# A change to a kernel

A Trainium2 kernel in Tile for eight cores. Each change is traced through the code before it is run; then its result is given, and at the end why.

## The inputs

From the reference program:

~~~python
kernel_name = 'mk_hybrid_d1_jaxref_r8_64d692'
~~~

The reference program's inputs, by name, type and shape, before any split over the cores:

~~~text
L0_attn_a_x: bfloat16 [16, 256, 128]
L0_attn_a_wq: bfloat16 [128, 128]
L0_attn_a_bq: bfloat16 [128]
L0_attn_a_wk: bfloat16 [128, 128]
L0_attn_a_bk: bfloat16 [128]
L0_attn_a_wv: bfloat16 [128, 128]
L0_attn_a_bv: bfloat16 [128]
L0_attn_a_wo: bfloat16 [128, 128]
L0_attn_a_bo: bfloat16 [128]
L0_attn_b_W_qkv: bfloat16 [128, 384]
L0_attn_b_b_qkv: bfloat16 [384]
L0_attn_b_W_proj: bfloat16 [128, 128]
L0_attn_b_b_proj: bfloat16 [128]
L0_ffn_Wr: bfloat16 [128, 8]
L0_ffn_Wg: bfloat16 [8, 128, 512]
L0_ffn_Wu: bfloat16 [8, 128, 512]
L0_ffn_Wd: bfloat16 [8, 512, 128]
~~~

## The kernel

This version passes the check below. Parts that the changes do not touch are left out, as marked.

~~~python
import math
import numpy as np
import ml_dtypes
from contextlib import ExitStack
from concourse import mybir
import concourse.bass as bass
import concourse.tile as tile
F32 = mybir.dt.float32
BF = mybir.dt.bfloat16
ALU = mybir.AluOpType
ACTF = mybir.ActivationFunctionType
AX = mybir.AxisListType
ALL = ("core_a", "core_b", "hbm")
DEPTH_SCALE = 1.0 / math.sqrt(12)
SAFE = 60.0
# ... lines 16 to 20 left out
def kernel(tc, ins, outs):
# ... lines 22 to 24 left out
    V, S, T, G = nc.vector, nc.scalar, nc.tensor, nc.gpsimd
    st = ExitStack()
    with st:
        cst = st.enter_context(tc.tile_pool(name="cst", bufs=1))
        wk = st.enter_context(tc.tile_pool(name="wk", bufs=2))
        ps = st.enter_context(tc.tile_pool(name="ps", bufs=1, space=bass.MemoryType.PSUM))
        def psum(shape, dt, tag, name):
            return ps.tile(shape, dt, tag=tag, bufs={"s": 4, "po": 1, "m": 2, "y": 1}[tag], name=name)
        def after(a, b):
            tc.add_manual_dep(a.ins, b.ins.name,
                              mybir.DependencyInfo(mybir.DependencyClass.NoSync, mybir.DependencyReason.DATA),
                              reason="order")
        x_nat = cst.tile([128, 4, 128], BF, name="x_nat")
        wA = cst.tile([128, 4, 128], BF, name="wA")
        bqk = cst.tile([128, 6], BF, name="bqk")
        bbc = cst.tile([128, 4, 128], BF, name="bbc")
        kk = np.arange(128)
        tri = (kk[:, None] <= kk[None, :]).astype(np.float32)
        mr = np.stack([kk // 8 % 4 == r for r in range(4)] + [kk // 32 == g for g in range(4)], axis=1)
        c_bf = np.concatenate([
            np.eye(128), mr, kk[:, None] // 8 == kk[None, :] // 8, tri, tri, np.ones((128, 128)),
            np.tile(np.arange(1, 129)[None, :], (128, 1)), (tri - 1.0) * 30000.0, (tri - 1.0) * 30000.0,
        ], axis=1).astype(ml_dtypes.bfloat16)
        c_bd = nc.inline_tensor(c_bf, name="c_bf")
        cb = cst.tile([128, 1032], BF, name="cb")
        ident = cb[:, 0:128]
        triU = cb[:, 264:392]
        tri2 = cb[:, 264:520]
        onesm = cb[:, 520:648]
        iota = cb[:, 648:776]
        neg2 = cb[:, 776:1032]
        def xload(b):
            nc.sync.dma_start(x_nat[:, 2 * b:2 * b + 2, :], x_in[b, :, :].rearrange("(t p) c -> p t c", p=128))
        def bload(i, ap):
            nc.sync.dma_start(bbc[:, i, :], ap.rearrange("(o c) -> o c", o=1).to_broadcast([128, 128]))
# ... lines 60 to 72 stand in the diff
        nc.sync.dma_start(wA[:, 3, :], ins["L0_attn_a_wo"][:, :])
        x_prm = cst.tile([128, 2, 256], BF, name="x_prm")
        nc.sync.dma_start(x_prm[:], x_in[:, :, :].rearrange("b (p u) c -> p b (u c)", u=2))
        bload(1, ins["L0_attn_a_bo"][:])
        cload(4, ins["L0_attn_a_bo"][:])
        wg = cst.tile([128, 8, 512], BF, name="wg")
        wu = cst.tile([128, 8, 512], BF, name="wu")
        wd = cst.tile([128, 8, 4, 128], BF, name="wd")
        for e in range(8):
            nc.sync.dma_start(wg[:, e, :], ins["L0_ffn_Wg"][e, :, :])
            nc.sync.dma_start(wu[:, e, :], ins["L0_ffn_Wu"][e, :, :])
            nc.sync.dma_start(wd[:, e, :, :], ins["L0_ffn_Wd"][e, :, :].rearrange("(p j) c -> p j c", j=4))
        wB = cst.tile([128, 384], BF, name="wB")
        nc.sync.dma_start(wB[:], ins["L0_attn_b_W_qkv"][:, :])
        wp = cst.tile([128, 128], BF, name="wp")
        nc.sync.dma_start(wp[:], ins["L0_attn_b_W_proj"][:, :])
        bqkvb = ins["L0_attn_b_b_qkv"]
        nc.sync.dma_start(bqk[:, 2:4], bqkvb[0:256].rearrange("(i c) -> c i", c=128))
# ... lines 91 to 98 stand in the diff
        mhalf = cst.tile([128, 4], F32, name="mhalf")
        PTs = [cst.tile([128, 16, 512], BF, name="PT%d" % b) for b in range(2)]
        qgz = cst.tile([128, 4, 256], BF, name="qgz")
        G.memset(qgz[:], 0.0)
        pzs = []
        for i in range(9):
            pz = psum([128, 512], F32, "s", "pz")
            T.matmul(pz[:], dumi[:, 0:128], dumi[:], start=True, stop=True)
        onesf = cst.tile([1, 128], F32, name="onesf")
        onesc = cst.tile([128, 1], F32, name="onesc")
        vaug = cst.tile([128, 4, 16, 9], BF, name="vaug")
        okf = cst.tile([128, 16], F32, name="okf")
        okt = okf[:, 8:16]
        resb = cst.tile([128, 2, 256], F32, name="resb")
        res = cst.tile([128, 2, 256], F32, name="res")
        cf = cst.tile([128, 264], F32, name="cf")
        mskf = cf[:, 128:132]
        mskg = cf[:, 132:136]
        identf = cf[:, 0:128]
        blkf = cf[:, 136:264]
        bqs = cst.tile([128, 1], F32, name="bqs")
        def early_consts():
            V.memset(mhalf[:], -0.5)
            V.memset(PTs[0][:, :, 0:128], 0.0)
            V.memset(onesf[:], 1.0)
            V.memset(onesc[:], 1.0)
            V.memset(vaug[:, :, :, 8:9], 1.0)
            V.memset(okf[:], 1.0)
        def mid_consts():
            V.tensor_copy(cf[:], cb[:, 0:264])
            V.tensor_scalar(bqs[:], bqk[:, 0:1], 1.0 / math.sqrt(8.0), None, ALU.mult)
        bqb = cst.tile([128, 1], F32, name="bqb")
# ... lines 131 to 136 stand in the diff
                pc = psum([128, 8], F32, "m", "pc")
                T.matmul(pc[:], onesm, wr[:], start=True, stop=True)
                V.scalar_tensor_tensor(wrc[:], pc[:], -1.0 / 128.0, wr[:], ALU.mult, ALU.add)
            pt = psum([128, 128], BF, "m", "ptw")
# ... lines 141 to 200 stand in the diff
            T.matmul(pq[:, 0, :], Wq, xT[:], start=True, stop=True)
# ... lines 202 to 217 stand in the diff
                    rows = slice(32 * g, 32 * g + 32)
# ... lines 219 to 256 stand in the diff
            V.tensor_copy(fs[:, 1:2], pb[:, 0:1])
            V.tensor_scalar(okf[:, 4 + b:5 + b], pb[:, 1:2], SAFE * SAFE, fs[:, 1:2], ALU.mult, ALU.is_ge)
            yield
        def xlog(b, kind):
# ... lines 261 to 267 stand in the diff
            px = psum([128, 3, 8], F32, "m", "pxl")
            for u in range(2):
                lh = xT[:].rearrange("c (p u) -> c u p", u=2)[:, u, :] if kind == "a" else xT[:, u * 128:(u + 1) * 128]
                T.matmul(px[:, u, :], lh, wr[:], start=True, stop=True)
            T.matmul(px[:, 2, :], bqk[:, i:i + 1].to_broadcast([128, 128]), wrc[:], start=True, stop=True)
# ... lines 273 to 406 stand in the diff
                    T.matmul(pg[:, e:e + 1], GG[:, t, e, :], cw[:, t, e:e + 1], start=(t == 0), stop=(t == 1))
            V.tensor_scalar(gt[:], pg[:], 0.5 * DEPTH_SCALE, None, ALU.mult)
            yield
            for hf in range(2):
                es = slice(4 * hf, 4 * hf + 4)
                pS = psum([128, 4, 2, 128], BF, "m", "pS")
                for e in range(4):
                    for t in range(2):
                        T.transpose(pS[:, e, t, :], GG[:, t, 4 * hf + e, :], ident)
                S.copy(ST[:, es, :], pS[:].rearrange("p e t c -> p e (t c)"))
                yield
            mx = wk.tile([128, 4], F32, tag="mxp", name="mxp")
            V.tensor_reduce(mx[:, 0:1], pm[:], AX.XY, ALU.max)
            V.tensor_reduce(mx[:, 1:3].unsqueeze(2), sel[:], AX.X, ALU.add)
            V.tensor_tensor(mx[:, 3:4], mx[:, 1:2], mx[:, 2:3], ALU.max)
            k = (2 if fi == 0 else 6) + b
# ... lines 423 to 524 stand in the diff
            ng = [sl.tile([128, 128], BF, name="ng%d" % i) for i in range(2)]
            V.tensor_scalar(ng[0][:], triU, 1.0, -NEG, ALU.subtract, ALU.mult)
            V.tensor_tensor(ng[1][:], triU, ident, ALU.subtract)
            V.tensor_scalar(ng[1][:], ng[1][:], 1.0, -NEG, ALU.subtract, ALU.mult)
            nm = [sl.tile([128, 2, 128], BF, name="nm%d" % i) for i in range(2)]
            for i in range(2):
                V.memset(nm[i][:], 0.0)
            big8 = sl.tile([128, 4, 8], F32, name="big8")
            V.memset(big8[:], 3.0e38)
            def ln(bt):
                n = len(bt)
                st6 = sl.tile([128, n, 6], F32, name="s_st6")
                mv = sl.tile([128, n, 2], F32, name="s_mv")
                for i, t in enumerate(bt):
                    V.bn_stats(st6[:, i, :], rv[:, t, :])
                for i, t in enumerate(bt):
                    V.bn_aggr(mv[:, i, :], st6[:, i, :])
                ve = sl.tile([128, n], F32, name="s_ve")
                V.tensor_scalar_add(ve[:], mv[:, :, 1], 1e-5)
                rs = sl.tile([128, n], F32, name="s_rs")
                G.tensor_tensor(rs[:], ve[:], mhalf[:, 0:n], ALU.pow)
                xn = sl.tile([128, n, 128], BF, name="s_xn")
                for i, t in enumerate(bt):
                    V.tensor_scalar(xn[:, i, :], rv[:, t, :], mv[:, i, 0:1], rs[:, i:i + 1], ALU.subtract, ALU.mult)
                pt = psum([128, n, 128], BF, "m", "s_pt")
                for i in range(n):
                    T.transpose(pt[:, i, :], xn[:, i, :], ident)
                xT = sl.tile([128, n * 128], BF, name="s_xT")
                V.tensor_copy(xT[:], pt[:].rearrange("p n c -> p (n c)"))
                return xT
            def attn(b, kind):
                bt = [2 * b, 2 * b + 1]
                xT = ln(bt)
                if kind == "a":
                    Wq, Wk, Wv, Wout = (wA[:, i, :] for i in range(4))
                    i0 = 0
                else:
                    Wq, Wk, Wv, Wout = wB[:, 0:128], wB[:, 128:256], wB[:, 256:384], wp[:]
                    i0 = 2
                bq, bk = bqk[:, i0:i0 + 1], bqk[:, i0 + 1:i0 + 2]
                bv, bo = bbc[:, i0, :], bbc[:, i0 + 1, :]
                pq = psum([128, 2, 256], F32, "m", "s_pq")
                T.matmul(pq[:, 0, :], Wq, xT[:], start=True, stop=True)
                T.matmul(pq[:, 1, :], Wk, xT[:], start=True, stop=True)
                kf = sl.tile([128, 256], BF, name="s_kf")
                V.tensor_scalar(kf[:], pq[:, 1, :], bk, None, ALU.add)
                k4 = sl.tile([128, 4, 256], BF, name="s_k4")
                for r in range(4):
                    V.tensor_scalar(k4[:, r, :], kf[:], mskf[:, r:r + 1], None, ALU.mult)
                qT = sl.tile([128, 256], BF, name="s_qT")
                q32 = sl.tile([128, 256], F32, name="s_q32")
                V.tensor_scalar(q32[:], pq[:, 0, :], bq, None, ALU.add)
                if kind == "a":
                    V.tensor_scalar(qT[:], q32[:], 1.0 / math.sqrt(8.0), None, ALU.mult)
                else:
                    sq = sl.tile([128, 256], F32, name="s_sq")
                    fr = sl.tile([128, 2], F32, name="s_fr")
                    V.tensor_tensor_reduce(sq[:], q32[:], q32[:], 1.0, 0.0, ALU.mult, ALU.add, fr[:, 0:1])
                    V.tensor_reduce(fr[:, 1:2], xT[:], AX.X, ALU.add, apply_absolute_value=True)
                    pf = psum([128, 512], F32, "m", "s_pf")
                    T.matmul(pf[:, 0:1], blkf, fr[:, 0:1], start=True, stop=True)
                    T.matmul(pf[0:1, 128:256], fr[:, 1:2], identf, start=True, stop=True)
                    im = sl.tile([1, 2], F32, name="s_im")
                    V.reduce_max(im[:, 0:1], pf[0:1, 128:256], axis=AX.X)
                    V.tensor_scalar(im[:, 1:2], im[:, 0:1], im[:, 0:1], 0.25, ALU.mult, ALU.mult)
                    T.matmul(pf[:, 256:257], onesf[:], im[:, 1:2], start=True, stop=True)
                    fs = sl.tile([128, 3], F32, name="s_fs")
                    V.tensor_copy(fs[:, 0:1], pf[:, 0:1])
                    V.tensor_scalar(fs[:, 1:2], pf[:, 256:257], fs[:, 0:1], None, ALU.mult)
                    G.tensor_tensor(fs[:, 2:3], fs[:, 1:2], mhalf[:, 0:1], ALU.pow)
                    V.tensor_scalar(qT[:], q32[:], fs[:, 2:3], None, ALU.mult)
                pv = psum([128, 2, 128], F32, "m", "s_pv")
                for i in range(2):
                    T.matmul(pv[:, i, :], xT[:, i * 128:(i + 1) * 128], Wv, start=True, stop=True)
# ... lines 599 to 601 left out
                for h in range(16):
                    g, r = h // 4, h % 4
                    rows = slice(32 * g, 32 * g + 32)
                    p1 = psum([128, 2, 2, 128], F32, "s", "s_p1")
# ... lines 606 to 623 left out
                PT = PTs[b]
                for h in range(16):
                    g, r = h // 4, h % 4
                    rows = slice(32 * g, 32 * g + 32)
                    p2 = psum([128, 2, 2, 128], F32, "s", "s_p2")
                    hs = ident[:, h:h + 1].to_broadcast([128, 128])
                    for kt in range(2):
                        for qt in range(2):
                            qs = slice(qt * 128, (qt + 1) * 128)
# ... lines 633 to 639 left out
                po = psum([128, 2, 16, 9], F32, "po", "s_po")
# ... lines 641 to 652 left out
                aT = sl.tile([128, 2, 128], BF, name="s_aT")
                V.tensor_copy(aT[:], pa[:])
                pr = psum([128, 2, 128], F32, "m", "s_pr")
# ... lines 656 to 659 left out
            def ffn(dst):
                bt = [0, 1, 2, 3]
                xT = ln(bt)
                pl = psum([128, 4, 8], F32, "m", "s_pl")
                for t in bt:
                    T.matmul(pl[:, t, :], xT[:, t * 128:(t + 1) * 128], wr[:], start=True, stop=True)
                lg = sl.tile([128, 4, 8], F32, name="s_lg")
                V.tensor_copy(lg[:], pl[:])
                t8 = sl.tile([128, 4, 8], F32, name="s_t8")
# ... lines 669 to 674 left out
                sel = sl.tile([128, 4, 8], F32, name="s_sel")
                V.tensor_tensor(sel[:], lr[:], lg[:], ALU.not_equal)
                ld = sl.tile([128, 4, 8], F32, name="s_ld")
                V.tensor_tensor(ld[:], lg[:], t8[:, :, 0:1].to_broadcast([128, 4, 8]), ALU.subtract)
                ex = sl.tile([128, 4, 8], F32, name="s_ex")
                S.activation(ex[:], ld[:], ACTF.Exp)
                V.tensor_tensor(ex[:], ex[:], sel[:], ALU.mult)
                sm = sl.tile([128, 8], F32, name="s_sm")
# ... lines 683 to 686 left out
                py = psum([128, 4, 128], F32, "y", "s_py")
                for e in range(8):
# ... lines 689 to 693 left out
                    for j in range(4):
                        pg = psum([128, 512], F32, "s", "s_pg")
# ... lines 696 to 719 left out
        with tc.If(okr < OKMIN, preferred_fallthrough_block=False):
            with tc.tile_pool(name="sl", bufs=1) as sl:
                slow_path(sl)
        every = cst.tile([128, 8, 512], BF, name="every")
        with tc.collective(replica_groups=[list(range(8))], shared_outs=[every[:]], sems=1) as cc:
            (recv,) = cc.sems
            cc.remote_dma_broadcast_einops(every[:], mine[:].rearrange("p b c -> p (b c)"), remote_sem=recv, repeat="R p f -> S p R f")
# ... lines 727 to 729 left out
~~~

## The check

Each version is built for the chip and then run in the instruction-level simulator with its race detector on. The run must end, and the outputs must be finite and agree with the reference within bounds. A version can fail by a data race, a semaphore race, a deadlock, NaN or inf, wrong values, a read of memory that it has not written, or a refusal by the build. The simulator fills memory that was never written with NaN and refuses most reads of bytes that still belong to an earlier tile. Tile gives a tile its slot at its first write; tiles of one tag take their slots in the order in which the code first writes them, while other ready work may be reordered; a deadlock over slots is found when the kernel is built.

## Change 1, to the kernel above

~~~diff
--- before.py
+++ after.py
@@ -60,13 +60,13 @@
         def cload(i, ap):
             nc.sync.dma_start(bqk[:, i:i + 1], ap.rearrange("(c o) -> c o", o=1))
         xload(0)
+        xload(1)
         nc.scalar.dma_start(cb[:], c_bd[:, :])
         nc.sync.dma_start(wA[:, 1, :], ins["L0_attn_a_wk"][:, :])
         nc.scalar.dma_start(wA[:, 0, :], ins["L0_attn_a_wq"][:, :])
         cload(0, ins["L0_attn_a_bq"][:])
         nc.scalar.dma_start(wA[:, 2, :], ins["L0_attn_a_wv"][:, :])
         cload(1, ins["L0_attn_a_bk"][:])
-        xload(1)
         bload(0, ins["L0_attn_a_bv"][:])
         wr = cst.tile([128, 8], BF, name="wr")
         nc.sync.dma_start(wr[:], ins["L0_ffn_Wr"][:, :])
@@ -91,8 +91,9 @@
         bload(2, bqkvb[256:384])
         bload(3, ins["L0_attn_b_b_proj"][:])
         cload(5, ins["L0_attn_b_b_proj"][:])
+        man = tc.manual_schedule(engines={mybir.EngineType.PE, mybir.EngineType.Activation, mybir.EngineType.DVE})
+        man.__enter__()
         dumi = cst.tile([128, 512], BF, name="dumi")
-        DVE = mybir.EngineType.DVE
         V.memset(dumi[:], 0.0)
         dumo = cst.tile([128, 2], F32, name="dumo")
         S.activation(dumo[:, 0:1], dumi[:, 0:1], ACTF.Exp)
@@ -131,6 +132,26 @@
         ww = cst.tile([128, 2, 8], BF, name="ww")
         wrc = cst.tile([128, 8], BF, name="wrc")
         xls = [cst.tile([128, 2, 8], F32, name="xls%d" % b) for b in range(2)]
+        C = [dict(), dict()]
+        def stats(src):
+            st6 = wk.tile([128, 2, 6], F32, tag="st6", bufs=4, name="st6")
+            mv = wk.tile([128, 2, 2], F32, tag="mv", bufs=4, name="mv")
+            for i in range(2):
+                V.bn_stats(st6[:, i, :], src[:, i, :])
+            for i in range(2):
+                V.bn_aggr(mv[:, i, :], st6[:, i, :])
+            ve = wk.tile([128, 2], F32, tag="ve", bufs=4, name="ve")
+            V.tensor_scalar_add(ve[:], mv[:, :, 1], 1e-5)
+            rs = wk.tile([128, 2], F32, tag="rs", bufs=4, name="rs")
+            G.tensor_tensor(rs[:], ve[:], mhalf[:, 0:2], ALU.pow)
+            return mv, ve, rs
+        def normalize(src, mv, rs):
+            xn = wk.tile([128, 2, 128], BF, tag="xn", name="xn")
+            for i in range(2):
+                V.tensor_scalar(xn[:, i, :], src[:, i, :], mv[:, i, 0:1], rs[:, i:i + 1], ALU.subtract, ALU.mult)
+            return xn
+        def rview(b):
+            return res[:, b, :].rearrange("p (u c) -> p u c", u=2)
         def router_weights(kind):
             i, Wout = (0, wA[:, 3, :]) if kind == "a" else (1, wp[:])
             if kind == "a":
@@ -141,60 +162,36 @@
             T.transpose(pt[:], Wout, ident)
             wt = wk.tile([128, 128], BF, tag="wt", name="wt")
             V.tensor_copy(wt[:], pt[:])
+            yield
             pw = psum([128, 8], F32, "m", "pww")
             T.matmul(pw[:], wt[:], wrc[:], start=True, stop=True)
             V.tensor_copy(ww[:, i, :], pw[:])
             yield
-        def stats(src, anchor=None):
-            st6 = wk.tile([128, 2, 6], F32, tag="st6", bufs=4, name="st6")
-            mv = wk.tile([128, 2, 2], F32, tag="mv", bufs=4, name="mv")
-            for i in range(2):
-                bs = V.bn_stats(st6[:, i, :], src[:, i, :])
-                if anchor is not None:
-                    after(bs, anchor)
-                V.bn_aggr(mv[:, i, :], st6[:, i, :])
-            ve = wk.tile([128, 2], F32, tag="ve", bufs=4, name="ve")
-            V.tensor_scalar_add(ve[:], mv[:, :, 1], 1e-5)
-            rs = wk.tile([128, 2], F32, tag="rs", bufs=4, name="rs")
-            G.tensor_tensor(rs[:], ve[:], mhalf[:, 0:2], ALU.pow)
-            return mv, ve, rs
-        def layernorm(src, anchor=None, mid=None):
-            mv, ve, rs = stats(src, anchor)
-            if mid is not None:
-                mid()
-            xn = wk.tile([128, 2, 128], BF, tag="xn", name="xn")
-            for i in range(2):
-                V.tensor_scalar(xn[:, i, :], src[:, i, :], mv[:, i, 0:1], rs[:, i:i + 1], ALU.subtract, ALU.mult)
+        def addb(b, kind):
+            src = x_prm if kind == "a" else res
+            i = 1 if kind == "a" else 3
+            G.tensor_tensor(resb[:, b, :].rearrange("p (u c) -> p u c", u=2), src[:, b, :].rearrange("p (u c) -> p u c", u=2),
+                            bbc[:, i, :].unsqueeze(1).to_broadcast([128, 2, 128]), ALU.add)
+        def w_of(kind):
+            if kind == "a":
+                return [wA[:, i, :] for i in range(4)] + [bqk[:, 0:1], bqk[:, 1:2], bbc[:, 0, :]]
+            return [wB[:, 0:128], wB[:, 128:256], wB[:, 256:384], wp[:], bqk[:, 2:3], bqk[:, 3:4], bbc[:, 2, :]]
+        def prep(b, kind):
+            c = C[b]
+            src = x_nat[:, 2 * b:2 * b + 2, :] if kind == "a" else rview(b)
+            Wq, Wk, Wv, Wout, bq, bk, bv = w_of(kind)
+            c["Wout"] = Wout
+            mv, ve, rs = stats(src)
+            c["ve"], c["rs"] = ve, rs
+            yield
+            xn = normalize(src, mv, rs)
+            yield
             pt = psum([128, 2, 128], BF, "m", "pt")
             for i in range(2):
                 T.transpose(pt[:, i, :], xn[:, i, :], ident)
             xT = wk.tile([128, 256], BF, tag="xT", name="xT")
             V.tensor_copy(xT[:], pt[:].rearrange("p n c -> p (n c)"))
-            return xT, ve, rs
-        C = [dict(), dict()]
-        def addb(b, kind):
-            src = x_prm if kind == "a" else res
-            i = 1 if kind == "a" else 3
-            G.tensor_tensor(resb[:, b, :].rearrange("p (u c) -> p u c", u=2), src[:, b, :].rearrange("p (u c) -> p u c", u=2),
-                            bbc[:, i, :].unsqueeze(1).to_broadcast([128, 2, 128]), ALU.add)
-            yield
-        def prep(b, kind):
-            c = C[b]
-            if kind == "a":
-                if b == 0:
-                    xT, ve, rs = layernorm(x_nat[:, 0:2, :], mid=mid_consts)
-                else:
-                    xT, ve, rs = layernorm(x_nat[:, 2:4, :], anchor=c["anchor"])
-                Wq, Wk, Wv, Wout = (wA[:, i, :] for i in range(4))
-                bq, bk = bqk[:, 0:1], bqk[:, 1:2]
-                bv = bbc[:, 0, :]
-            else:
-                xT, ve, rs = layernorm(res[:, b, :].rearrange("p (u c) -> p u c", u=2))
-                Wq, Wk, Wv, Wout = wB[:, 0:128], wB[:, 128:256], wB[:, 256:384], wp[:]
-                bq, bk = bqk[:, 2:3], bqk[:, 3:4]
-                bv = bbc[:, 2, :]
-            c["Wout"], c["xT"], c["Wv"], c["bv"] = Wout, xT, Wv, bv
-            c["ve"], c["rs"] = ve, rs
+            c["xT"] = xT
             yield
             pq = psum([128, 2, 256], F32, "m", "pq")
             T.matmul(pq[:, 1, :], Wk, xT[:], start=True, stop=True)
@@ -202,16 +199,27 @@
             qk = wk.tile([128, 2, 256], BF, tag="qk", name="qk")
             k4 = wk.tile([128, 4, 256], BF, tag="k4", name="k4")
             c["qk"], c["k4"] = qk, k4
-            V.tensor_scalar(qk[:, 1, :], pq[:, 1, :], bk, None, ALU.add)
             if kind == "a":
-                bqf, qs = bqs, 1.0 / math.sqrt(8.0)
+                bqf, qs, ms = bqs, 1.0 / math.sqrt(8.0), mskf
             else:
                 bqf, qs = bqb, 1.0
                 if b == 0:
                     V.tensor_copy(bqb[:], bq)
                 fr = wk.tile([128, 3], F32, tag="fr", name="fr")
+                fs = wk.tile([128, 8], F32, tag="fs", name="fs")
                 sq = wk.tile([128, 256], BF, tag="sq", name="sq")
+                im = wk.tile([1, 2], F32, tag="im", name="im")
+                V.tensor_reduce(fr[:, 2:3], xT[:], AX.X, ALU.add, apply_absolute_value=True)
                 S.activation(sq[:], pq[:, 0, :], ACTF.Square, bias=bqb[:], accum_out=fr[:, 0:1])
+                yield
+                pf = psum([128, 512], F32, "m", "pf")
+                T.matmul(pf[0:1, 128:256], fr[:, 2:3], identf, start=True, stop=True)
+                V.reduce_max(im[:, 0:1], pf[0:1, 128:256], axis=AX.X)
+                V.tensor_scalar(im[:, 1:2], im[:, 0:1], im[:, 0:1], 0.25, ALU.mult, ALU.mult)
+                yield
+                T.matmul(pf[:, 0:1], blkf, fr[:, 0:1], start=True, stop=True)
+                T.matmul(pf[:, 256:257], onesf[:], im[:, 1:2], start=True, stop=True)
+            V.tensor_scalar(qk[:, 1, :], pq[:, 1, :], bk, None, ALU.add)
             if b == 0:
                 qg = qgz
                 for g in range(4):
@@ -219,38 +227,48 @@
                     S.activation(qg[rows, g, :], pq[rows, 0, :], ACTF.Identity, bias=bqf[rows], scale=qs)
             else:
                 qg = wk.tile([128, 4, 256], BF, tag="qg", bufs=1, name="qg")
-                V.tensor_scalar(qk[:, 0, :], pq[:, 0, :], bq, qs, ALU.add, ALU.mult)
             c["qg"] = qg
-            ms = mskf
             if kind == "b":
-                V.tensor_reduce(fr[:, 2:3], xT[:], AX.X, ALU.add, apply_absolute_value=True)
-                pf = psum([128, 512], F32, "m", "pf")
-                T.matmul(pf[:, 0:1], blkf, fr[:, 0:1], start=True, stop=True)
-                T.matmul(pf[0:1, 128:256], fr[:, 2:3], identf, start=True, stop=True)
-                im = wk.tile([1, 2], F32, tag="im", name="im")
-                V.reduce_max(im[:, 0:1], pf[0:1, 128:256], axis=AX.X)
-                V.tensor_scalar(im[:, 1:2], im[:, 0:1], im[:, 0:1], 0.25, ALU.mult, ALU.mult)
-                T.matmul(pf[:, 256:257], onesf[:], im[:, 1:2], start=True, stop=True)
-                fs = wk.tile([128, 8], F32, tag="fs", name="fs")
                 V.tensor_copy(fs[:, 0:1], pf[:, 0:1])
                 V.tensor_scalar(fs[:, 2:3], pf[:, 256:257], fs[:, 0:1], None, ALU.mult)
                 G.tensor_tensor(fs[:, 3:4], fs[:, 2:3], mhalf[:, 0:1], ALU.pow)
-                V.tensor_scalar(fs[:, 4:8], mskf, fs[:, 3:4], None, ALU.mult)
                 ms = fs[:, 4:8]
-                c["fr"], c["i4"] = fr, (im, pf, fs)
+                c["fr"], c["im"], c["fs"] = fr, im, fs
+            if b == 1:
+                V.tensor_scalar(qk[:, 0, :], pq[:, 0, :], bq, qs, ALU.add, ALU.mult)
+            yield
+            pv = psum([128, 2, 128], F32, "m", "pv")
+            for i in range(2):
+                T.matmul(pv[:, i, :], xT[:, i * 128:(i + 1) * 128], Wv, start=True, stop=True)
+            if kind == "b":
+                V.tensor_scalar(ms, mskf, fs[:, 3:4], None, ALU.mult)
+            V.tensor_scalar(k4[:, 0, :], qk[:, 1, :], ms[:, 0:1], None, ALU.mult)
             if b == 1:
                 for g in range(4):
                     V.tensor_scalar(qg[:, g, :], qk[:, 0, :], mskg[:, g:g + 1], None, ALU.mult)
-            yield
-            for r in range(4):
-                c["k4i"] = V.tensor_scalar(k4[:, r, :], qk[:, 1, :], ms[:, r:r + 1], None, ALU.mult)
+            for r in range(1, 4):
+                V.tensor_scalar(k4[:, r, :], qk[:, 1, :], ms[:, r:r + 1], None, ALU.mult)
+            V.tensor_tensor(vaug[:, 2 * b:2 * b + 2, :, 0:8], pv[:].rearrange("p t (h d) -> p t h d", d=8),
+                            bv.rearrange("p (h d) -> p h d", d=8).unsqueeze(1).to_broadcast([128, 2, 16, 8]), ALU.add)
+            yield
+        def bound_a(b):
+            mq = wk.tile([128, 3], F32, tag="mq", name="mq")
+            qk = C[b]["qk"]
+            qs = C[b]["qg"][:].rearrange("p g c -> p (g c)") if b == 0 else qk[:, 0, :]
+            V.tensor_reduce(mq[:, 0:1], qs, AX.X, ALU.max, apply_absolute_value=True)
+            V.tensor_reduce(mq[:, 1:2], qk[:, 1, :], AX.X, ALU.max, apply_absolute_value=True)
+            V.tensor_tensor(mq[:, 2:3], mq[:, 0:1], mq[:, 1:2], ALU.mult)
+            yield
+            pm = psum([128, 1], F32, "m", "pmx")
+            T.matmul(pm[:], blkf, mq[:, 2:3], start=True, stop=True)
+            V.tensor_scalar(okf[:, b:b + 1], pm[:], SAFE, None, ALU.is_le)
             yield
         def bound_b(b):
             c = C[b]
-            qk, fr = c["qk"], c["fr"]
-            im, pf, fs = c["i4"]
+            qk, fr, im, fs = c["qk"], c["fr"], c["im"], c["fs"]
             sq = wk.tile([128, 256], BF, tag="sq", name="sq2")
             V.tensor_tensor_reduce(sq[:], qk[:, 1, :], qk[:, 1, :], 1.0, 0.0, ALU.mult, ALU.add, fr[:, 1:2])
+            yield
             pb = psum([128, 2], F32, "m", "pb")
             T.matmul(pb[:, 0:1], blkf, fr[:, 1:2], start=True, stop=True)
             T.matmul(pb[:, 1:2], onesf[:], im[:, 1:2], start=True, stop=True)
@@ -261,7 +279,8 @@
             c = C[b]
             xT, ve, rs = c["xT"], c["ve"], c["rs"]
             if kind == "a":
-                _, ve, rs = stats(x_prm[:, b, :].rearrange("p (u c) -> p u c", u=2), c["k4i"])
+                _, ve, rs = stats(x_prm[:, b, :].rearrange("p (u c) -> p u c", u=2))
+                yield
             i = 4 if kind == "a" else 5
             sd = wk.tile([128, 2], F32, tag="sd", name="sd")
             V.tensor_tensor(sd[:], ve[:], rs[:], ALU.mult)
@@ -273,134 +292,119 @@
             V.tensor_tensor(xls[b][:], px[:, 0:2, :], sd[:].unsqueeze(2).to_broadcast([128, 2, 8]), ALU.mult)
             V.tensor_tensor(xls[b][:], xls[b][:], px[:, 2:3, :].to_broadcast([128, 2, 8]), ALU.add)
             yield
-        def vproj(b, kind):
-            c = C[b]
-            xT, Wv, bv = c["xT"], c["Wv"], c["bv"]
-            pv = psum([128, 2, 128], F32, "m", "pv")
-            for i in range(2):
-                T.matmul(pv[:, i, :], xT[:, i * 128:(i + 1) * 128], Wv, start=True, stop=True)
-            V.tensor_tensor(vaug[:, 2 * b:2 * b + 2, :, 0:8], pv[:].rearrange("p t (h d) -> p t h d", d=8),
-                            bv.rearrange("p (h d) -> p h d", d=8).unsqueeze(1).to_broadcast([128, 2, 16, 8]), ALU.add)
-            yield
-        def scores(b, kind):
-            c = C[b]
-            k4, qg, PT = c["k4"], c["qg"], PTs[b]
-            c["exps"] = []
-            for r in range(4):
-                for g in range(4):
-                    h = 4 * g + r
-                    p2 = psum([128, 512], F32, "s", "p2")
-                    o = 128 if kind == "a" else 0
-                    pem = kind == "a" and b == 1
-                    if pem:
-                        T.matmul(p2[:, 128:384], ident, neg2, start=True, stop=False, skip_group_check=True)
-                    T.matmul(p2[:, o:256], k4[:, r, 128:256], qg[:, g, o:256], start=not pem, stop=True, skip_group_check=pem)
-                    T.matmul(p2[:, 256:512], k4[:, r, 0:128], qg[:, g, :], start=not pem, stop=True, skip_group_check=pem)
-                    c["exps"].append(S.activation(PT[:, h, o:512], p2[:, o:512], ACTF.Exp))
-                if kind == "a" and b == 0:
-                    eng = V
-                    d = PT[:].rearrange("p (g r) c -> p g r c", r=4)[:, :, r, 128:384]
-                    eng.tensor_tensor(d, d, tri2.unsqueeze(1).to_broadcast([128, 4, 256]), ALU.mult)
+        def attention(kind):
+            p2s = {}
+            o = 128 if kind == "a" else 0
+            def score(i):
+                c, h = C[i // 16], i % 16
+                g, r = h % 4, h // 4
+                k4, qg = c["k4"], c["qg"]
+                p2 = psum([128, 512], F32, "s", "p2")
+                p2s[i] = p2
+                pem = kind == "a"
+                if pem:
+                    T.matmul(p2[:, 128:384], ident, neg2, start=True, stop=False, skip_group_check=True)
+                T.matmul(p2[:, o:256], k4[:, r, 128:256], qg[:, g, o:256], start=not pem, stop=True, skip_group_check=pem)
+                T.matmul(p2[:, 256:512], k4[:, r, 0:128], qg[:, g, :], start=not pem, stop=True, skip_group_check=pem)
+            def pv(i):
+                b, h = i // 16, i % 16
+                h = 4 * (h % 4) + h // 4
+                c, PT = C[b], PTs[b]
+                if i % 16 == 0:
+                    c["po"] = psum([128, 2, 16, 9], F32, "po" if b == 0 else "y", "po")
+                for u in range(2):
+                    for kt in range(2):
+                        blk = PT[:, h, 256 * (1 - kt):256 * (2 - kt)]
+                        if kind == "a":
+                            lh = blk.rearrange("p (c w) -> p c w", w=2)[:, :, u]
+                        else:
+                            lh = blk[:, u * 128:(u + 1) * 128]
+                        T.matmul(c["po"][:, u, h, :], lh, vaug[:, 2 * b + kt, h, :], start=(kt == 0), stop=(kt == 1))
+            for i in range(3):
+                score(i)
+            for i in range(32):
+                h = 4 * (i % 4) + (i % 16) // 4
+                S.activation(PTs[i // 16][:, h, o:512], p2s.pop(i)[:, o:512], ACTF.Exp)
+                if i + 3 < 32:
+                    score(i + 3)
+                if i >= 1:
+                    pv(i - 1)
                 yield
-        def pv(b, kind):
-            c, PT = C[b], PTs[b]
-            po = psum([128, 2, 16, 9], F32, "po", "po")
-            c["po"] = po
-            for r in range(4):
-                for g in range(4):
-                    h = 4 * g + r
-                    for u in range(2):
-                        for kt in range(2):
-                            blk = PT[:, h, 256 * (1 - kt):256 * (2 - kt)]
-                            if kind == "a":
-                                lh = blk.rearrange("p (c w) -> p c w", w=2)[:, :, u]
-                            else:
-                                lh = blk[:, u * 128:(u + 1) * 128]
-                            T.matmul(po[:, u, h, :], lh, vaug[:, 2 * b + kt, h, :], start=(kt == 0), stop=(kt == 1))
-                yield
-        def fin(b, kind):
+            pv(31)
+            yield
+        def fin_route(b, fi):
             c = C[b]
             po = c["po"]
+            src = rview(b)
             rd = wk.tile([128, 2, 16], F32, tag="rd", name="rd")
             V.reciprocal(rd[:], po[:, :, :, 8])
             on = wk.tile([128, 2, 16, 8], BF, tag="on", name="on")
             V.tensor_tensor(on[:], po[:, :, :, 0:8], rd[:].unsqueeze(3).to_broadcast([128, 2, 16, 8]), ALU.mult)
-            i = 0 if kind == "a" else 1
+            yield
             pa = psum([128, 2, 128], BF, "m", "pa")
             for u in range(2):
                 T.transpose(pa[:, u, :], on[:, u].rearrange("p h d -> p (h d)"), ident)
             aT = wk.tile([128, 2, 128], BF, tag="aT", name="aT")
             V.tensor_copy(aT[:], pa[:])
+            yield
             pr = psum([128, 272], F32, "m", "pr")
             for u in range(2):
-                T.matmul(pr[:, 256 + 8 * u:264 + 8 * u], aT[:, u, :], ww[:, i, :], start=True, stop=True)
+                T.matmul(pr[:, 256 + 8 * u:264 + 8 * u], aT[:, u, :], ww[:, fi, :], start=True, stop=True)
             for u in range(2):
                 T.matmul(pr[:, u * 128:(u + 1) * 128], aT[:, u, :], c["Wout"], start=True, stop=True)
             lg = wk.tile([128, 2, 8], F32, tag="lg", name="lg")
-            c["lg"] = lg
             V.tensor_tensor(lg[:], xls[b][:], pr[:, 256:272].rearrange("p (u e) -> p u e", u=2), ALU.add)
-            V.tensor_tensor(res[:, b, :], resb[:, b, :], pr[:, 0:256], ALU.add)
-            yield
-        def bound_a(b):
-            qk = C[b]["qk"]
-            mq = wk.tile([128, 3], F32, tag="mq", name="mq")
-            qs = C[b]["qg"][:].rearrange("p g c -> p (g c)") if b == 0 else qk[:, 0, :]
-            i0 = V.tensor_reduce(mq[:, 0:1], qs, AX.X, ALU.max, apply_absolute_value=True)
-            i1 = V.tensor_reduce(mq[:, 1:2], qk[:, 1, :], AX.X, ALU.max, apply_absolute_value=True)
-            for i in (i0, i1):
-                after(i, C[1]["k4i"])
-            V.tensor_tensor(mq[:, 2:3], mq[:, 0:1], mq[:, 1:2], ALU.mult)
-            pm = psum([128, 1], F32, "m", "pmx")
-            T.matmul(pm[:], blkf, mq[:, 2:3], start=True, stop=True)
-            V.tensor_scalar(okf[:, b:b + 1], pm[:], SAFE, None, ALU.is_le)
-            yield
-        def route(b, fi):
-            c = C[b]
-            src = res[:, b, :].rearrange("p (u c) -> p u c", u=2)
-            pl = c["lg"]
             t8 = wk.tile([128, 2, 8], F32, tag="t8", name="t8")
             for t in range(2):
-                V.max(t8[:, t, :], pl[:, t, :])
+                V.max(t8[:, t, :], lg[:, t, :])
             sel = wk.tile([128, 2, 8], BF, tag="sel", name="sel")
-            V.tensor_tensor(sel[:], pl[:], t8[:, :, 1:2].to_broadcast([128, 2, 8]), ALU.is_ge)
+            V.tensor_tensor(sel[:], lg[:], t8[:, :, 1:2].to_broadcast([128, 2, 8]), ALU.is_ge)
+            V.tensor_tensor(res[:, b, :], resb[:, b, :], pr[:, 0:256], ALU.add)
+            yield
+            mv, ve, rs = stats(src)
             pp = psum([128, 2, 8], F32, "m", "pp")
             T.matmul(pp[:, 0, :], triU, sel[:, 0, :], start=True, stop=True)
             T.matmul(pp[:, 1, :], onesm, sel[:, 0, :], start=True, stop=False)
             T.matmul(pp[:, 1, :], triU, sel[:, 1, :], start=False, stop=True)
-            mv, ve, rs = stats(src)
-            yield
-            xn = wk.tile([128, 2, 128], BF, tag="xn", name="xn")
-            for i in range(2):
-                V.tensor_scalar(xn[:, i, :], src[:, i, :], mv[:, i, 0:1], rs[:, i:i + 1], ALU.subtract, ALU.mult)
-            pm = wk.tile([128, 2, 8], F32, tag="pm", name="pm")
+            pm = wk.tile([128, 2, 8], BF, tag="pm", name="pm")
             V.tensor_tensor(pm[:], pp[:], sel[:], ALU.mult)
-            sm = wk.tile([128, 2, 1], F32, tag="sm", name="sm")
-            V.tensor_tensor(sm[:], t8[:, :, 0:1], t8[:, :, 1:2], ALU.add)
-            ld = wk.tile([128, 2, 8], F32, tag="ld", name="ld")
-            V.scalar_tensor_tensor(ld[:], pl[:], 2.0, sm[:].to_broadcast([128, 2, 8]), ALU.mult, ALU.subtract)
-            yield
             GG = wk.tile([128, 2, 8, 128], BF, tag="GG", name="GG")
             xg = wk.tile([128, 8, 128], BF, tag="xg", name="xg")
             ST = wk.tile([128, 8, 256], BF, tag="ST", name="ST")
             gt = wk.tile([128, 8], F32, tag="gt", name="gt")
             c["rt"] = (xg, ST, gt)
-            for es in (slice(0, 2), slice(2, 4), slice(4, 8)):
-                n = es.stop - es.start
-                for e in range(es.start, es.stop):
-                    for t in range(2):
-                        V.tensor_scalar(GG[:, t, e, :], iota, pm[:, t, e:e + 1], None, ALU.is_equal)
-                px = psum([128, n, 128], F32, "m", "px")
+            def onehot(e0, e1):
+                n = e1 - e0
+                V.tensor_tensor(GG[:, :, e0:e1, :], iota.unsqueeze(1).unsqueeze(1).to_broadcast([128, 2, n, 128]),
+                                pm[:, :, e0:e1].unsqueeze(3).to_broadcast([128, 2, n, 128]), ALU.is_equal)
+            def gather(e0, e1):
+                px = psum([128, e1 - e0, 128], F32, "m", "px")
                 for t in range(2):
-                    T.matmul(px[:], xn[:, t, :], GG[:, t, es, :], start=(t == 0), stop=(t == 1))
-                S.copy(xg[:, es, :], px[:])
-                yield
-            th = wk.tile([128, 2, 8], F32, tag="th", name="th")
+                    T.matmul(px[:], xn[:, t, :], GG[:, t, e0:e1, :], start=(t == 0), stop=(t == 1))
+                S.copy(xg[:, e0:e1, :], px[:])
+            onehot(0, 2)
+            yield
+            xn = normalize(src, mv, rs)
+            onehot(2, 4)
+            yield
+            gather(0, 2)
+            yield
+            gather(2, 4)
+            onehot(4, 8)
+            sm = wk.tile([128, 2, 1], F32, tag="sm", name="sm")
+            V.tensor_tensor(sm[:], t8[:, :, 0:1], t8[:, :, 1:2], ALU.add)
+            ld = wk.tile([128, 2, 8], F32, tag="ld", name="ld")
+            V.scalar_tensor_tensor(ld[:], lg[:], 2.0, sm[:].to_broadcast([128, 2, 8]), ALU.mult, ALU.subtract)
             hr = wk.tile([128, 2], F32, tag="hr", name="hr")
             V.tensor_scalar(hr[:], rs[:], 0.5, None, ALU.mult)
+            yield
+            gather(4, 8)
+            th = wk.tile([128, 2, 8], F32, tag="th", name="th")
             for t in range(2):
                 S.activation(th[:, t, :], ld[:, t, :], ACTF.Tanh, scale=hr[:, t:t + 1])
             cw = wk.tile([128, 2, 8], BF, tag="cw", name="cw")
             V.scalar_tensor_tensor(cw[:], th[:], 1.0, sel[:], ALU.add, ALU.mult)
+            yield
             pg = psum([128, 8], F32, "m", "pgt")
             for e in range(8):
                 for t in range(2):
@@ -423,102 +427,119 @@
             V.tensor_scalar(okf[:, k:k + 1], mx[:, 0:1], float(CAP), None, ALU.is_le)
             V.tensor_scalar(okt[:, k - 2:k - 1], mx[:, 3:4], 2.0, None, ALU.is_le)
             yield
-        def experts(b, dst):
-            c = C[b]
-            xg, ST, gt = c["rt"]
-            py = psum([128, 2, 128], F32, "y", "py")
-            pe = psum([128, 4, 128], F32, "po", "pe")
-            c["silus"] = []
-            hhs = {}
-            def up(e):
+        def experts(dst):
+            sgs, hhs, pus, ybs, pys = {}, {}, {}, {}, {}
+            def up(i):
+                b, e = i // 8, i % 8
+                xg = C[b]["rt"][0]
                 pg = psum([128, 4, 128], F32, "s", "pg")
-                pu = psum([128, 4, 128], F32, "s", "pu")
+                pus[i] = psum([128, 4, 128], F32, "s", "pu")
                 for j in range(4):
                     T.matmul(pg[:, j, :], wg[:, e, j::4], xg[:, e, :], start=True, stop=True)
                 for j in range(4):
-                    T.matmul(pu[:, j, :], wu[:, e, j::4], xg[:, e, :], start=True, stop=True)
-                sg = wk.tile([128, 4, 128], BF, tag="sg", bufs=3, name="sg")
-                c["silus"].append(S.activation(sg[:], pg[:], ACTF.Silu))
-                hhs[e] = wk.tile([128, 4, 128], BF, tag="hh", bufs=4, name="hh")
-                V.tensor_tensor(hhs[e][:], sg[:], pu[:], ALU.mult)
-            def down(e):
+                    T.matmul(pus[i][:, j, :], wu[:, e, j::4], xg[:, e, :], start=True, stop=True)
+                sgs[i] = wk.tile([128, 4, 128], BF, tag="sg", bufs=3, name="sg")
+                S.activation(sgs[i][:], pg[:], ACTF.Silu)
+            def mul(i):
+                hhs[i] = wk.tile([128, 4, 128], BF, tag="hh", bufs=4, name="hh")
+                V.tensor_tensor(hhs[i][:], sgs.pop(i)[:], pus.pop(i)[:], ALU.mult)
+            def down(i):
+                b, e = i // 8, i % 8
+                gt = C[b]["rt"][2]
+                pe = psum([128, 128], F32, "po" if e % 2 == 0 else "m", "pe")
+                hh = hhs.pop(i)
                 for j in range(4):
-                    T.matmul(pe[:, e % 4, :], hhs[e][:, j, :], wd[:, e, j, :], start=(j == 0), stop=(j == 3))
-                yb = wk.tile([128, 128], BF, tag="yb", bufs=4, name="yb")
-                S.activation(yb[:], pe[:, e % 4, :], ACTF.Copy, scale=gt[:, e:e + 1])
+                    T.matmul(pe[:], hh[:, j, :], wd[:, e, j, :], start=(j == 0), stop=(j == 3))
+                ybs[i] = wk.tile([128, 128], BF, tag="yb", bufs=5, name="yb")
+                S.activation(ybs[i][:], pe[:], ACTF.Copy, scale=gt[:, e:e + 1])
+            def scat(i):
+                b, e = i // 8, i % 8
+                ST = C[b]["rt"][1]
+                if e == 0:
+                    pys[b] = psum([128, 2, 128], F32, "y", "py")
+                yb = ybs.pop(i)
                 for u in range(2):
-                    T.matmul(py[:, u, :], ST[:, e, u * 128:(u + 1) * 128], yb[:], start=(e == 0 and u == 0), stop=(e == 7), skip_group_check=True)
-            up(0)
-            yield
-            for e in range(1, 8):
-                up(e)
+                    T.matmul(pys[b][:, u, :], ST[:, e, u * 128:(u + 1) * 128], yb[:], start=(e == 0 and u == 0), stop=(e == 7), skip_group_check=True)
+                if e == 7:
+                    V.tensor_tensor(dst[:, b, :], res[:, b, :], pys[b][:].rearrange("p u c -> p (u c)"), ALU.add)
+            for i in range(20):
+                if i < 16:
+                    up(i)
+                if 0 <= i - 1 < 16:
+                    mul(i - 1)
+                if 0 <= i - 2 < 16:
+                    down(i - 2)
+                if i < 16:
+                    if i >= 4:
+                        scat(i - 4)
+                elif i == 16:
+                    scat(12)
+                    scat(13)
+                elif i < 19:
+                    scat(i - 3)
                 yield
-                down(e - 1)
-                yield
-            down(7)
-            yield
-            V.tensor_tensor(dst[:, b, :], res[:, b, :], py[:].rearrange("p u c -> p (u c)"), ALU.add)
-            yield
         def run(*gens):
             for g in gens:
                 for _ in g:
                     pass
-        def chain(*gens):
-            for g in gens:
-                yield from g
-        def step(*gens):
-            for g in gens:
-                next(g, None)
+        def drive(main, plan, slots):
+            for i in range(slots):
+                for g, n in plan.get(i, ()):
+                    for _ in range(n):
+                        next(g, None)
+                next(main, None)
         mine = cst.tile([128, 2, 256], BF, name="mine")
-        pre = None
+        early_consts()
+        p0, p1 = prep(0, "a"), prep(1, "a")
+        next(p0)
+        mid_consts()
+        next(p1)
+        next(p0)
+        next(p0)
+        next(p1)
+        G.memset(PTs[1][:, :, 0:128], 0.0)
+        run(p0)
         for fi, kind in enumerate("ab"):
-            sc0, sc1 = scores(0, kind), scores(1, kind)
-            p0, p1 = pv(0, kind), pv(1, kind)
+            att = attention(kind)
+            addb(0, kind)
+            rw, xl0, xl1 = router_weights(kind), xlog(0, kind), xlog(1, kind)
+            bnd = bound_a if kind == "a" else bound_b
+            b0, b1 = bnd(0), bnd(1)
             if kind == "a":
-                with tc.manual_schedule(engines={DVE}):
-                    early_consts()
-                    run(prep(0, kind))
-                C[1]["anchor"] = C[0]["k4i"]
-                G.memset(PTs[1][:, :, 0:128], 0.0)
-                side = chain(vproj(0, kind), prep(1, kind), vproj(1, kind), router_weights(kind), addb(0, kind), xlog(0, kind),
-                             addb(1, kind), xlog(1, kind), bound_a(0))
+                plan = {2: [(p1, 1)], 4: [(p1, 1)], 6: [(p1, 1)], 8: [(rw, 1)], 10: [(rw, 1), (xl0, 1)], 12: [(xl1, 1), (xl0, 1)], 14: [(b0, 1), (xl1, 1)]}
             else:
-                side = chain(xlog(0, kind), prep(1, kind), vproj(1, kind), addb(1, kind), xlog(1, kind), bound_b(0))
-            step(sc0, side, side, side, sc0, side, p0, side, sc0, side, p0, side, sc0, p0, side)
-            run(side)
-            step(p0, p0)
-            r0 = chain(fin(0, kind), route(0, fi))
-            step(r0, r0, sc1, p1, r0, sc1, p1, r0, r0, sc1, p1, r0, sc1)
-            if pre is not None:
-                after(C[0]["exps"][0], pre)
-            after(C[1]["exps"][0], C[0]["exps"][-1])
-            dummy = S.activation(dumo[:, 1:2], dumi[:, 0:1], ACTF.Silu)
-            after(dummy, C[1]["exps"][-1])
+                p1 = prep(1, "b")
+                plan = {0: [(p1, 1)], 3: [(p1, 1)], 4: [(p1, 1)], 5: [(p1, 1)], 6: [(p1, 1)], 7: [(p1, 1)], 8: [(p1, 1), (rw, 1)], 9: [(p1, 1), (rw, 1)],
+                        11: [(xl0, 1)], 13: [(xl1, 1)], 15: [(b0, 1)]}
+            drive(att, plan, 17)
+            addb(1, kind)
+            run(xl0)
+            r0 = fin_route(0, fi)
+            plan = {0: [(r0, 1)], 2: [(r0, 1), (b0, 1)], 4: [(r0, 1)], 6: [(r0, 1)], 8: [(r0, 1)], 10: [(r0, 1)], 11: [(xl1, 1)], 12: [(r0, 1)], 13: [(b1, 1)], 15: [(b1, 1)]}
+            drive(att, plan, 16)
+            run(att, xl1)
+            S.activation(dumo[:, 1:2], dumi[:, 0:1], ACTF.Silu)
             dst = res if fi == 0 else mine
-            run(p1, r0)
-            x0 = experts(0, dst)
-            r1 = chain(fin(1, kind), route(1, fi))
+            r1 = fin_route(1, fi)
+            ex = experts(dst)
+            next(r0)
+            next(r1)
             if kind == "a":
-                r1 = chain(r1, bound_a(1))
+                p0 = prep(0, "b")
             else:
-                r1 = chain(r1, bound_b(1))
-            for _ in range(18):
-                step(r1, x0)
-            run(r1, x0)
-            after(C[0]["silus"][0], dummy)
-            x1 = experts(1, dst)
-            if kind == "a":
-                side = chain(prep(0, "b"), vproj(0, "b"), addb(0, "b"), router_weights("b"))
-            else:
-                side = iter(())
-            step(x1)
-            for _ in range(17):
-                step(x1, side)
-            run(x1, side)
-            after(C[1]["silus"][0], C[0]["silus"][-1])
-            if kind == "a":
-                pre = S.activation(dumo[:, 0:1], dumi[:, 0:1], ACTF.Exp)
-                after(pre, C[1]["silus"][-1])
+                p0 = iter(())
+            plan = {1: [(r0, 1), (r1, 1)], 2: [(r0, 1), (r1, 1)], 3: [(r0, 1), (r1, 1)], 4: [(r0, 1), (r1, 1)], 5: [(r0, 1), (r1, 1)], 6: [(r1, 1)], 7: [(r1, 1)],
+                    8: [(r1, 1)], 9: [(r1, 1)], 10: [(r1, 1)], 11: [(r1, 1)],
+                    13: [(p0, 1)], 14: [(p0, 1)], 15: [(p0, 1)], 16: [(p0, 1)], 17: [(p0, 1)], 18: [(p0, 1)], 19: [(p0, 1)]}
+            for i in range(20):
+                for g, n in plan.get(i, ()):
+                    for _ in range(n):
+                        next(g, None)
+                next(ex, None)
+                if i == 15 and kind == "a":
+                    S.activation(dumo[:, 0:1], dumi[:, 0:1], ACTF.Exp)
+            run(r0, r1, ex, p0)
+        man.__exit__(None, None, None)
         def slow_path(sl):
             rv = res[:].rearrange("p b (u c) -> p (b u) c", u=2)
             V.tensor_copy(rv, x_prm[:].rearrange("p b (u c) -> p (b u) c", u=2))
~~~

### Trace

1. The hunks in order.
- Loads: `xload(1)` moves up on the sync queue; the bytes are unchanged.
- `man = tc.manual_schedule(engines={PE, Activation, DVE})` is entered before `dumi` and left after the layer loop. All three engines now keep written order.
- `stats`, `normalize`, `rview` replace `layernorm`; tags `st6`, `mv`, `ve`, `rs` (4 each) and `xn` (2).
- `router_weights` gains a yield after `wt`. `addb` loses its yield and becomes a plain call.
- `prep` is cut by more yields; tiles `pt`, `pq`, `pf`, `pv` in PSUM tag "m" (2 slots). `vproj` is folded in.
- `bound_a`, `bound_b`, `xlog` gain yields; tag "m".
- `attention` replaces `scores` and `pv`: tag "s" (4), and `po` in "po" for b=0, "y" for b=1.
- `fin_route` merges `fin` and `route`; `pm` becomes BF; one-hots are made by broadcast.
- `experts` covers both batches in 20 trips; `pe` takes "po" for even e, "m" for odd e; `py` takes "y".
- The driver uses `drive` and plan dictionaries; the `after` edges go.

2. `addb` without yield. Is a call such as `addb(0, kind)` a generator that never runs? The body holds no yield, so the call issues `G.tensor_tensor` at once. `resb[:, 0]` is written before `fin_route(0)` reads it, and `addb(1, kind)` before `fin_route(1)`. Closed.

3. First names and reads. `early_consts()` writes `mhalf`, read by the `stats` pow. `mid_consts()` writes `cf` and `bqs` after the first segment of `p0`; `bqs` is read in segment 4, `mskf` in segment 5, so later. `PTs[1][:, :, 0:128]` is zeroed on GpSimd, and Tile tracks the reads in `pv`. Closed.

4. Tag "s" in `attention`. Three scores are issued first; trip i issues exp(i), then score(i+3). At trip 0, tiles 0 to 3 fill four slots; at trip 1, score(4) needs tile 0, whose exp is already ahead of it. At trip 28 the last score, 31, is issued. No cycle. For `experts`: `up(0)` takes pg, pu; `up(1)` takes two more; `mul(0)` follows in trip 1, so at trip 2 pg0 and pu0 have their last readers in front. Up to `up(15)` the same holds.

5. Tags "po" and "y". `po` for b=1 is in "y"; its readers are the reciprocal and multiply of `r1`'s first segment, issued before the expert loop. `scat(0)` writes `pys[0]` at trip 4, after them. `pys[0]` is read at `scat(7)`, trip 11, and `pys[1]` begins at trip 12. `po` of b=0 is read in `r0`'s first segment; the first `pe` in "po" comes at trip 2. Closed.

6. Tag "m" in the attention drives. Which "m" tile stays live across a yield? In `prep` of kind "a", `pq` is allocated and read within one segment. In kind "b", segments are: 1 stats; 2 normalize; 3 `pt`; 4 `pq` and the Square, then a yield; 5 `pf[0:1, 128:256]`, reduce_max, `im`, then a yield; 6 the other `pf` matmuls, the `qk` add, the `qg` activations, the `pf` reads; 7 `pv`. So `pq` lives over 4 to 6, and `pf` over 5 to 6: both slots of "m" are held between 5 and 6. For `p1` the plan steps slots 0, 3, 4, 5, 6, 7, 8 and 9: segments 4, 5, 6 fall at slots 5, 6, 7, `attention` uses no "m", and `rw` comes at slot 8 after segment 7. No third tile intervenes.

7. Same tiles in the expert loop, kind "a". The plan steps `p0 = prep(0, "b")` once at each of 13 to 19, before `next(ex)`: 13→1, 14→2, 15→3, 16→4, 17→5, 18→6, 19→7. Expert trip i runs `down(i - 2)`. At 15: `pt`, then `down(13)`, e=5, "m"; `pt`'s copy is ahead. At 16: `pq`, then `down(14)`, e=6, "po". At 17: segment 5 writes `pf`, so `pq` and `pf` hold both slots; then `down(15)` runs, e=7, odd: `pe = psum([128, 128], F32, "po" if e % 2 == 0 else "m", "pe")` asks for "m". No slot is free.

8. Can that `pe` wait it out? Its slot needs `pq` or `pf` released. `pq`'s last readers are in segment 6, slot 18: `V.tensor_scalar(qk[:, 1, :], pq[:, 1, :], ...)` and, since b == 0, four `S.activation(qg[rows, g, :], pq[rows, 0, :], ...)`. On Activation these stand behind `S.activation(ybs[i][:], pe[:], ACTF.Copy, ...)` of i=15, issued at 17, which reads `pe`. The Trainium skill's PSUM page says that ScalarE's queue is strict FIFO, and the manual schedule fixes the written order. So `pe` waits for the `qg` reads, which wait for the `yb` copy, which waits for `pe`.

9. The other slot: `pf`'s release needs segment 6's matmuls `T.matmul(pf[:, 0:1], blkf, ...)`, written on PE after the `pe` matmuls of `down(15)`, and then the DVE reads. That path also waits for `pe`. Both slots are closed in a cycle.

10. Could an earlier place save it? `r1` takes 12 segments: one before the loop, eleven at 1 to 11, so it holds nothing at 17. `i == 15` adds only an Exp on `dumo`. Nothing else frees "m". In layer "b", `p0` is empty, so the cycle arises only in layer "a", which always runs.

11. Remaining places. `fin_route` uses each "m" tile within its own segment. `ybs` live from trip i+2 to at most i+4, with 5 slots. `pm` in BF holds ranks up to 256, which bf16 holds exactly. `ww`, `xls` and `resb` are written before their readers.

12. Weighing: the slot cycle of steps 7 to 9 is fixed by written order, so it does not depend on timing, and it is found while the kernel is built, before any value is compared. No earlier fault showed. The forecast is a deadlock over the two "m" slots, between `pq`, `pf` and the `pe` of expert 7 in batch 1.

Verdict before the run: it deadlocks (chance of passing: 5 in 100).

### Result

The version deadlocked.

~~~text
concourse.bass_interp.DeadlockException: Deadlock detected!
Tile pe_1263 (needed by I-1264, InstMatmult from kernel.py::452) is waiting for a slot of tag 'm' of pool 'ps' (bufs=2); all of that tag's slots are held by pf_1259, pq_1234.
If the tiles on a line above must be live at the same time, raise bufs= for their tag or give some of them another tag.
Core 0, ins I-1265, InstMatmult from kernel.py::452 deadlocked waiting for instruction I-1264, InstMatmult from kernel.py::452 to start in instruction I-1265
Core 0, ins I-1266, InstMatmult from kernel.py::452 deadlocked waiting for instruction I-1265, InstMatmult from kernel.py::452 to start in instruction I-1266
Core 0, ins I-1269, InstActivation from kernel.py::454 deadlocked waiting for instruction I-1267, InstMatmult from kernel.py::452 to complete in instruction I-1269
Core 0, ins I-1270, InstMatmult from kernel.py::462 deadlocked waiting for instruction I-1267, InstMatmult from kernel.py::452 to start in instruction I-1270
Core 0, ins I-1271, InstMatmult from kernel.py::462 deadlocked waiting for instruction I-1270, InstMatmult from kernel.py::462 to start in instruction I-1271
Core 0, ins I-1272, InstMatmult from kernel.py::220 deadlocked waiting for instruction I-1271, InstMatmult from kernel.py::462 to start in instruction I-1272
Core 0, ins I-1273, InstMatmult from kernel.py::221 deadlocked waiting for instruction I-1272, InstMatmult from kernel.py::220 to start in instruction I-1273
Core 0, ins I-1275, InstActivation from kernel.py::227 deadlocked waiting for instruction I-1269, InstActivation from kernel.py::454 to start in instruction I-1275
Core 0, ins I-1276, InstActivation from kernel.py::227 deadlocked waiting for instruction I-1275, InstActivation fro
~~~

## Trying a fix

Steps 7 to 9 found this fault: pe_1263, wanted by I-1264, is the "m" tile of `down(15)`, while pq_1234 and pf_1259 hold both slots. I-1269 is its `yb` copy; I-1272 and I-1275 belong to segment 6. Segment 5 must come after `down(15)`.

~~~diff
--- before.py
+++ after.py
@@ -531,5 +531,5 @@
             plan = {1: [(r0, 1), (r1, 1)], 2: [(r0, 1), (r1, 1)], 3: [(r0, 1), (r1, 1)], 4: [(r0, 1), (r1, 1)], 5: [(r0, 1), (r1, 1)], 6: [(r1, 1)], 7: [(r1, 1)],
                     8: [(r1, 1)], 9: [(r1, 1)], 10: [(r1, 1)], 11: [(r1, 1)],
-                    13: [(p0, 1)], 14: [(p0, 1)], 15: [(p0, 1)], 16: [(p0, 1)], 17: [(p0, 1)], 18: [(p0, 1)], 19: [(p0, 1)]}
+                    13: [(p0, 1)], 14: [(p0, 1)], 15: [(p0, 1)], 16: [(p0, 1)], 18: [(p0, 2)], 19: [(p0, 1)]}
             for i in range(20):
                 for g, n in plan.get(i, ()):
~~~

At 17 only `pq` stays live, so `pe` of `down(15)` takes the other "m" slot, and its `yb` copy frees that slot for `pf` at 18. Trip 18 holds no `down`, and the seven steps of `p0` still add up. Layer "b" holds `pq` and `pf` over slots 5 to 7 with no other "m" tile. What remains is a value or race fault that the build error hid, in the many rewritten lines. Chance of passing: 86 in 100.

The patched version passed the check.

The run confirms that moving segment 5 behind `down(15)` lets the build order everything, and the check found no second fault; it did not run on a chip. The patch cures the fault and gives up the separate step between segments 5 and 6 of `prep(0, "b")`. "Segment 5 must come after `down(15)`" is too strong: another tag for that `pe` would also break the printed cycle.

## Why change 1 failed

The rule, from the code and the message: when a tile asks for a slot under a fixed written order, at least one slot of its tag must be free or hold a tile whose last readers do not wait for the tile that asks. One such slot is enough: in the patched version the last readers of `pq` still stand behind the `pe` of `down(15)`, which takes the other slot.

The earlier kernel wrote `pq` and `pf` with all their reads in one segment, kept its one `pe` in "po", and did not put PE and Activation under a manual schedule.

On a chip. The build stops while the instructions are being ordered, so no program exists and nothing reaches a chip.

The trace in hindsight. The forecast was right. Steps 7 to 9 decided it, and they hold, as does step 6, which cleared the same segments of `p1` in layer "b". The doubts closed in steps 2 to 5 and 11 get support from the patched version, which keeps all those lines and changes only the trips at which `p0` is stepped.

To carry over. When generators interleaved under a manual schedule share a tag, list the tiles live across each yield. Where they fill all the tag's slots, check that any further tile of that tag is asked for only after the readers that free one slot, or that those readers do not wait for it.
